# Bucket-rank computation for the edge scatter: per-column ranks built in PSUM by matmuls over double-buffered bf16 one-hots, replacing a vector scan and a row-count matmul

A Trainium2 kernel in raw Bass, reviewed for correctness before it was run.

## The reference

~~~python
import numpy as np
import jax
import jax.numpy as jnp
def _softmax(x, axis=-1):
    return jax.nn.softmax(x, axis=axis)
def _gelu(x):
    return jax.nn.gelu(x, approximate=True)
def _silu(x):
    return jax.nn.silu(x)
def _sigmoid(x):
    return jax.nn.sigmoid(x)
def _layernorm(x, axis=-1, eps=1e-05):
    m = jnp.mean(x, axis=axis, keepdims=True)
    v = jnp.var(x, axis=axis, keepdims=True)
    return (x - m) / jnp.sqrt(v + eps)
def _scatter_add(tgt, idx, src, axis=0):
    return tgt.at[idx].add(src)
def _segment_sum(src, seg, n):
    return jax.ops.segment_sum(src, seg, n)
kernel_name = 'mk_gnn_preln_d1_gnn_r32_bc9a25'
def setup_inputs(seed: int=0):
    np.random.seed(seed)
    _w = jnp.asarray
    def _rec_inputs():
        import jax
        import jax.numpy as jnp
        _gk = jax.random.key(seed)
        x = -0.0005121 + 1.001 * jax.random.normal(jax.random.fold_in(_gk, 1), (3125, 64), jnp.float32)
        _s = jax.random.randint(jax.random.fold_in(_gk, 2), (25000,), 0, 3125, jnp.int32)
        _d = jax.random.randint(jax.random.fold_in(_gk, 3), (25000,), 0, 3125, jnp.int32)
        _loop = jnp.arange(3125, dtype=jnp.int32)
        src = jnp.concatenate([_s, _d, _loop])
        dst = jnp.concatenate([_d, _s, _loop])
        _o = jnp.argsort(dst, stable=True)
        src = src[_o]
        dst = dst[_o]
        edge_attr_64 = 0.000189758 + 1.00013 * jax.random.normal(jax.random.fold_in(_gk, 12), (53125, 64), jnp.float32)
        return (x, src, dst, edge_attr_64)
    x, src, dst, edge_attr_64 = _rec_inputs()
    def _L0_gnn_setup():
        import jax, jax.numpy as jnp
        import numpy as np
        N_NODES = 50000
        N_EDGES = 25000
        IN_NODE = 64
        IN_EDGE = 64
        HIDDEN = 128
        OUT_NODE = 64
        def _linear_params(key, fan_in, fan_out):
            k1, k2 = jax.random.split(key)
            bound = 1.0 / np.sqrt(fan_in)
            W = jax.random.uniform(k1, (fan_out, fan_in), jnp.float32, -bound, bound)
            b = jax.random.uniform(k2, (fan_out,), jnp.float32, -bound, bound)
            return (W, b)
        key = jax.random.key(seed)
        ks = jax.random.split(key, 10)
        src_node_features = jax.random.normal(ks[0], (N_NODES, IN_NODE), jnp.float32)
        edge_index = jax.random.randint(ks[1], (2, N_EDGES), 0, N_NODES, dtype=jnp.int32).astype(jnp.int64)
        edge_attr = jax.random.normal(ks[2], (N_EDGES, IN_EDGE), jnp.float32)
        u = jax.random.normal(ks[3], (1, 16), jnp.float32)
        batch = jnp.zeros((N_NODES,), jnp.int64)
        W1a, b1a = _linear_params(ks[4], IN_NODE + IN_EDGE, HIDDEN)
        W1b, b1b = _linear_params(ks[5], HIDDEN, OUT_NODE)
        W2a, b2a = _linear_params(ks[6], IN_NODE + OUT_NODE, HIDDEN)
        W2b, b2b = _linear_params(ks[7], HIDDEN, OUT_NODE)
        Wr, br = _linear_params(ks[8], OUT_NODE + IN_NODE, OUT_NODE)
        return {'src_node_features': src_node_features, 'edge_index': edge_index, 'edge_attr': edge_attr, 'u': u, 'batch': batch, 'W1a': W1a, 'b1a': b1a, 'W1b': W1b, 'b1b': b1b, 'W2a': W2a, 'b2a': b2a, 'W2b': W2b, 'b2b': b2b, 'Wr': Wr, 'br': br}
    _L0_gnn_all = _L0_gnn_setup()
    _L0_gnn_in = {k: v for k, v in _L0_gnn_all.items() if k in ('u', 'W1a', 'b1a', 'W1b', 'b1b', 'W2a', 'b2a', 'W2b', 'b2b', 'Wr', 'br')}
    del _L0_gnn_all
    return {'x': x, 'src': src, 'dst': dst, 'edge_attr_64': edge_attr_64, 'L0_gnn_u': _L0_gnn_in['u'], 'L0_gnn_W1a': _L0_gnn_in['W1a'], 'L0_gnn_b1a': _L0_gnn_in['b1a'], 'L0_gnn_W1b': _L0_gnn_in['W1b'], 'L0_gnn_b1b': _L0_gnn_in['b1b'], 'L0_gnn_W2a': _L0_gnn_in['W2a'], 'L0_gnn_b2a': _L0_gnn_in['b2a'], 'L0_gnn_W2b': _L0_gnn_in['W2b'], 'L0_gnn_b2b': _L0_gnn_in['b2b'], 'L0_gnn_Wr': _L0_gnn_in['Wr'], 'L0_gnn_br': _L0_gnn_in['br']}
def reference(x, src, dst, edge_attr_64, L0_gnn_u, L0_gnn_W1a, L0_gnn_b1a, L0_gnn_W1b, L0_gnn_b1b, L0_gnn_W2a, L0_gnn_b2a, L0_gnn_W2b, L0_gnn_b2b, L0_gnn_Wr, L0_gnn_br):
    import jax
    import jax.numpy as jnp
    def _L0_gnn_ref(src_node_features, edge_index, edge_attr, u, batch, W1a, b1a, W1b, b1b, W2a, b2a, W2b, b2b, Wr, br):
        import jax, jax.numpy as jnp
        import numpy as np
        N_NODES = 50000
        N_EDGES = 25000
        IN_NODE = 64
        IN_EDGE = 64
        HIDDEN = 128
        OUT_NODE = 64
        def _linear_params(key, fan_in, fan_out):
            k1, k2 = jax.random.split(key)
            bound = 1.0 / np.sqrt(fan_in)
            W = jax.random.uniform(k1, (fan_out, fan_in), jnp.float32, -bound, bound)
            b = jax.random.uniform(k2, (fan_out,), jnp.float32, -bound, bound)
            return (W, b)
        n_nodes = src_node_features.shape[0]
        row, col = (edge_index[0], edge_index[1])
        msg = jnp.concatenate([src_node_features[col], edge_attr], axis=1)
        h = jax.nn.relu(msg @ W1a.T + b1a)
        h = h @ W1b.T + b1b
        sums = jax.ops.segment_sum(h, row, num_segments=n_nodes)
        counts = jax.ops.segment_sum(jnp.ones((h.shape[0],), h.dtype), row, num_segments=n_nodes)
        agg = sums / jnp.maximum(counts, 1.0)[:, None]
        z = jnp.concatenate([src_node_features, agg], axis=1)
        z = jax.nn.relu(z @ W2a.T + b2a)
        z = z @ W2b.T + b2b
        out = jnp.concatenate([z, src_node_features], axis=1) @ Wr.T + br
        return out
    edge_index = jnp.stack([src, dst])
    batch0 = jnp.zeros((3125,), jnp.int32)
    h = jnp.maximum(_layernorm(x, axis=-1), 0.0)
    x = x + _L0_gnn_ref(h, edge_index, edge_attr_64, L0_gnn_u, batch0, L0_gnn_W1a, L0_gnn_b1a, L0_gnn_W1b, L0_gnn_b1b, L0_gnn_W2a, L0_gnn_b2a, L0_gnn_W2b, L0_gnn_b2b, L0_gnn_Wr, L0_gnn_br)
    return x
_drawn_inputs = setup_inputs
def setup_inputs(seed=0):
    import zlib
    import numpy as np
    out = dict(_drawn_inputs(seed))
    spreads = {}
    factors = {'edge_attr_64': 8.0,
     'L0_gnn_W1a': 8.0,
     'L0_gnn_b1a': 31.231,
     'L0_gnn_W1b': 8.0,
     'L0_gnn_b1b': 60.644,
     'L0_gnn_b2a': 28.118,
     'L0_gnn_b2b': 11.325,
     'L0_gnn_br': 4.42}
    for name, (base, spread) in spreads.items():
        noise = np.random.default_rng([zlib.crc32(name.encode()), seed]).standard_normal(out[name].shape)
        drawn = base * np.exp(spread * noise) if base else spread * noise
        out[name] = jnp.asarray(drawn.astype(out[name].dtype))
    for name, factor in factors.items():
        out[name] = (out[name] * factor).astype(out[name].dtype)
    return out
~~~

## The kernel before

This version passed the check below.

Parts that the change does not touch are left out, as marked.

~~~python
import math
from contextlib import ExitStack
import concourse.bass as bass
from concourse import mybir
def gnn_layer(nc, x_chunks, x, src_cols, dst, dst_blocks, dst_cols, edges_T, w_early, w_late, out):
    f32, i32, bf16 = mybir.dt.float32, mybir.dt.int32, mybir.dt.bfloat16
    ALU, ACT, AX = mybir.AluOpType, mybir.ActivationFunctionType, mybir.AxisListType
    N, D = x.shape
    HID = 128
    EP = edges_T.shape[1]
    GE, BE, K = 1024, 512, 8
    NG, NBK, NP = EP // GE, EP // BE, EP // GE // 2
    E_REAL = 53125
    NB, BN = 25, 125
    NQ, PK = NB + 1, 2 * K
    WS, HB = 64, 256
    NW, KW = EP // HB, GE // HB
    LEAD = 26
    STEP, CARRY = N * HB // E_REAL, 17
    assert (STEP * CARRY + 1) * E_REAL == N * HB * CARRY
    def window(i, c):
        j = 2 * KW * i + c
        return STEP * j + j // CARRY - LEAD
    PAD_L, PAD_R = 32, 40
    assert window(0, 0) >= -PAD_L and window(NP - 1, KW - 1) + 2 * WS <= N + PAD_R
    MAGIC = 1.5 * 2 ** 23
    BIG = float(2 ** 18)
    EPS = 1e-5
    PAIRS = [8, 8, 6, 3, 1]
    NPH = len(PAIRS)
    STARTS = [sum(PAIRS[:ph]) for ph in range(NPH + 1)]
    assert STARTS[-1] == NP
    FIRST_GROUP = [2 * STARTS[ph] for ph in range(NPH + 1)]
# ... lines 34 to 36 left out
    C = [math.ceil((expected(ph) + 4 * math.sqrt(expected(ph))) / 128) for ph in range(NPH)]
    ROOM = [32 * math.ceil((C[ph] * 128 - expected(ph) + 4.5 * math.sqrt(expected(ph))) / 32) for ph in range(NPH)]
    LEAST = [C[ph] * 128 - ROOM[ph] for ph in range(NPH)]
    assert all(0 < ROOM[ph] <= min(256, C[ph] * 128) for ph in range(NPH))
    BEGIN = [sum(C[:ph]) * NB * 128 for ph in range(NPH)]
    SLOTS = sum(C) * NB * 128
    RW, SW = HID + 16, HID + 1
    MARK = HID
    X_PARTS = [(0, 2), (2, 9), (9, NB)]
    HALVES = [(0, 112), (112, BN)]
    CLEAR_PIECES = [(0, 7), (7, 13), (13, 19), (19, NB)]
    PAIRS_BEFORE_CLEAR = 2
    EB, DB, WB, PB = 3, 4, 2, 4
    TPR = 12
    RR = 4
    Z_BUCKETS, H_BUCKETS = 4, 4
# ... lines 53 to 64 left out
    ROUNDS_FROM, STEADY_UNTIL, A_GROUP, A_LATE_GROUP = 7, 44, 12, 24
    AFTER_PHASE = 4
# ... lines 67 to 86 left out
    def last_touch(r):
        kind, ph, b0, m = rounds[r]
        return max([q for q in range(r) if rounds[q][0] == "sum" and rounds[q][2] < b0 + m and b0 < rounds[q][2] + rounds[q][3]],
                   default=None)
    with ExitStack() as ctx:
        def sb(name, shape, dt=f32):
            return ctx.enter_context(nc.sbuf_tensor(name, shape, dt))
        def sem(name):
            return ctx.enter_context(nc.semaphore(name))
        ident = sb("ident", [128, 128])
        below = sb("below", [128, 128], bf16)
        not_below = sb("not_below", [128, 128], bf16)
        ones_row = sb("ones_row", [1, 128])
        place = sb("place", [128, 1])
        rec_mark = sb("rec_mark", [128, 1])
        marks = sb("marks", [128, BN])
        bucket_row = sb("bucket_row", [128, NQ])
        restart = sb("restart", [128, NQ, PK])
        base = sb("base", [1, NPH, NQ])
        zeros = sb("zeros", [128, 2 * RW])
        warm = sb("warm", [1, 1])
        we_in = sb("we_in", [128, HID])
        wl = sb("wl", [128, 643])
        wc = sb("wc", [HID, HID])
        w2r = sb("w2r", [HID, D])
        z_bias = sb("z_bias", [HID, 1])
        v_row = sb("v_row", [1, HID])
        w1b, w2a_r, w2a_h, w2b = (wl[0:D, k * 128:(k + 1) * 128] for k in range(4))
        wrz, br, wrh_bias = wl[0:D, 512:512 + D], wl[D:D + 1, 512:512 + D], wl[0:D + 1, 576:576 + D]
        b2b_last = wl[0:D, 642 - D:643]
# ... lines 117 to 126 left out
        starts = sb("starts", [128, 13 * CARRY])
        lane = sb("lane", [128, NP, KW])
        cols_in = sb("cols_in", [NBK, 2, HB], i32)
        block_no = sb("block_no", [NBK, 2])
        col_stat = sb("col_stat", [NBK, 6, 2])
        bad = sb("bad", [1, 16])
        flag = sb("flag", [1, 1], i32)
        src_in = sb("src_in", [128, NG, K], i32)
        srcq = sb("srcq", [128, NG, K])
        srci = sb("srci", [128, NG, K])
        mark = sb("mark", [128, NG, K])
        limit = sb("limit", [128, NG, K])
        eq = sb("eq", [128, NQ, PK])
        incl = sb("incl", [128, NQ, PK])
        slot_t = sb("slot_t", [128, NQ, PK])
        rowcnt = sb("rowcnt", [128, NQ], bf16)
        pos = sb("pos", [128, 3, PK])
        beyond = sb("beyond", [128, PB, K])
        pos_i = sb("pos_i", [128, PB, K], i32)
        region_fill = sb("region_fill", [1, NQ])
        dstb = sb("dstb", [128, DB // 2, GE], i32)
        eo = sb("eo", [128, EB, GE])
        pw = sb("pw", [128, WB, KW, HID])
        pay = sb("pay", [128, PB, K, RW])
        rows = sb("rows", [128, RR, TPR, RW])
        oh2 = sb("oh2", [128, 2, TPR, BN])
        sums = sb("sums", [BN, NB, SW])
        tot = sb("tot", [BN, 2, 3, SW])
# ... lines 155 to 160 left out
        slots_dram = nc.dram_tensor("slots_dram", (SLOTS + 128 * PB * K, RW), f32, kind="Internal").ap()
        proj_dram = nc.dram_tensor("proj_dram", (N, HID), f32, kind="Internal").ap()
        flat_rows = rows[:].rearrange("p r t w -> p (r t w)")
        node_row = flat_rows[:, 0:NB * BN]
        s_row = flat_rows[:, NB * BN:NB * BN + SW]
        pg = flat_rows[:, 3400:3400 + HID]
        s_ea = flat_rows[:, 3600:3600 + HID]
        s_miss = flat_rows[0:1, 3800:3800 + 3 * BN]
        s_onehot = pay[:].rearrange("p u k w -> p (u k w)")[:, 0:NB * BN].rearrange("p (b i) -> p b i", b=NB)
        dst_at = sb("dst_at", [128, 1], i32)
        dst_all = sb("dst_all", [128, NG * K], i32)
        bank = ctx.enter_context(nc.psum_tensor("bank", [128, 8, 512], f32))
        RANK = bank[:, 6, 0:NQ]
        names = dict(
            beyond="overflow_rows_numbered", hp="hT_margins_zeroed", sz="sums_zeroed", zero="zeros_made", pad="row_ends_set", id="identity_made", const="constants_made", v="vector_step",
            xc="x_centered", sq="squares", var="variance_made", sd="deviation", rx="relu_of_centered", h="h_made",
            hTt="h_transposed", hTe="hT_evacuated",
            lane="lanes_made", ones="ones_row_set", pw="window_projected", pc="window_copied",
            wm="weights_combined", we="combined_evacuated",
            oh="onehot_made", H="hidden_made", rl="hidden_relu", pos="slots_ready",
            rc="row_counts", rk="ranks_made", rs="ranks_read", rkd="ranks_moved_on", rkf="ranks_checked",
            bc="windows_checked", bt="check_transposed", ct="counts_transposed", bd="least_count",
            oh2="sum_onehot_made", ag="round_summed", tk="round_taken",
            xh="h_part_made", xhe="h_part_added", zh="z_h_made", zhe="z_h_evacuated",
            sb="mean_made", sT="mean_transposed", sTe="mean_T_evacuated", z="z_made", za="z_added", zr="z_relu",
            o="out_made", oe="out_added", out="out_stored", flag="flag_set")
        S = {k: sem(v) for k, v in names.items()}
# ... lines 188 to 197 left out
        L = {k: sem("slow_" + k) for k in ("dst", "ea", "pg", "H", "r", "hot", "use", "acc", "sums", "stage", "iota", "gate", "p", "pe", "pj",
# ... lines 199 to 213 left out
        ONES_EARLY = X_PARTS[0][1] * BN
# ... lines 215 to 222 left out
        NJ = len(tails)
        OUT_AT = [3, 6, NJ]
        block = ctx.enter_context(nc.Block())
        @block.sync
        def _(sp):
# ... lines 228 to 243 left out
            def load_edge_weights(u):
                sp.dma_start(pw[rest_half(u), u, :, :], w_early[WS + 1:WS + 1 + D, :].unsqueeze(1).to_broadcast((D, KW, HID))).then_inc(s_we[u], 16)
            def clear(ph, piece):
                n = ROOM[ph] // 2
                b0, b1 = CLEAR_PIECES[piece]
                per = slots_dram[BEGIN[ph]:BEGIN[ph] + NB * C[ph] * 128, :].rearrange("(b s) w -> b s w", b=NB)
                sp.dma_start(per[b0:b1, LEAST[ph]:, :].rearrange("b (p t) w -> p b (t w)", t=2),
                             zeros[0:n, :].unsqueeze(1).to_broadcast((n, b1 - b0, 2 * RW))).then_inc(s_fill[ph], 16)
            load_dst(0)
            load_edges(0)
# ... lines 254 to 259 left out
            sp.dma_start(hT[D:D + 1, ONES_EARLY:N].rearrange("o (a p) -> o a p", p=BN),
                         ones_row[:, 0:BN].unsqueeze(1).to_broadcast((1, (N - ONES_EARLY) // BN, BN))).then_inc(s_ones, 16)
            load_dst(2)
            load_edges(2)
# ... lines 264 to 316 left out
        def _(pool):
            G = nc.gpsimd
            def count(t, pattern, first, down):
                return G.iota(t, pattern=pattern, base=first, channel_multiplier=down, allow_small_or_imprecise_dtypes=True)
            G.memset(ident[:], 0.0).then_inc(S["id"], 1)
            count(place[:], [[0, 1]], 0, 1).then_inc(S["ones"], 1)
            count(starts[:].rearrange("p (a b) -> p a b", b=CARRY), [[HB, 13], [STEP, CARRY]], -LEAD, 0).then_inc(S["lane"], 1)
            pool.wait_ge(S["id"], 1)
            G.affine_select(out=ident[:], in_=ident[:], compare_op=ALU.not_equal, fill=1.0, base=0,
                            pattern=[[-1, 128]], channel_multiplier=1).then_inc(S["id"], 1)
            pool.wait_ge(S["id"], 2)
            G.memset(ones_row[:], 1.0).then_inc(S["ones"], 1)
            G.memset(hT[D:D + 1, 0:ONES_EARLY], 1.0).then_inc(S["ones"], 1)
            pool.wait_ge(S["ones"], 3)
            count(bucket_row[:], [[1, NQ]], 0, 0).then_inc(S["const"], 1)
            G.memset(restart[:], 1.0).then_inc(S["id"], 1)
            pool.wait_ge(S["id"], 3)
            G.memset(restart[:, :, 0:1], 0.0).then_inc(S["const"], 1)
            G.memset(below[:], 1.0)
            G.memset(not_below[:], 1.0)
            for ph in range(NPH):
                count(base[:, ph, 0:NB], [[C[ph] * 128, NB]], BEGIN[ph] - 1, 0)
            G.memset(base[:, :, NB:NQ], BIG).then_inc(S["id"], 1)
            pool.wait_ge(S["id"], 4)
            G.affine_select(out=below[:], in_=below[:], compare_op=ALU.is_gt, fill=0.0, base=0,
                            pattern=[[1, 128]], channel_multiplier=-1)
            G.affine_select(out=not_below[:], in_=not_below[:], compare_op=ALU.is_ge, fill=0.0, base=0,
                            pattern=[[-1, 128]], channel_multiplier=1).then_inc(S["const"], 1)
            count(beyond[:], [[128 * K, PB], [128, K]], SLOTS, 1).then_inc(S["beyond"], 1)
            count(block_no[:], [[1, 2]], 0, 2)
            count(rec_mark[:], [[0, 1]], 1, 1)
            count(marks[:], [[1, BN]], 1, 0).then_inc(S["const"], 1)
            pool.wait_ge(S["pad"], 1)
            for g in range(NG):
                u = g % PB
                if g == 2 * PAIRS_BEFORE_CLEAR:
                    pool.wait_ge(s_fill[0], 16 * len(CLEAR_PIECES))
                if g and g % 2 == 0 and g // 2 in STARTS:
                    pool.wait_ge(s_fill[STARTS.index(g // 2)], 16 * len(CLEAR_PIECES))
                pool.wait_ge(S["pos"], g + 1)
                pool.wait_ge(S["rl"], g + 1)
                for k in range(K):
                    pool.indirect_dma_start(out=slots_dram[:, :], out_offset=bass.IndirectOffsetOnAxis(ap=pos_i[:, u, k:k + 1], axis=0),
                                            in_=pay[:, u, k, :], in_offset=None, bounds_check=None).then_inc(s_sc[u], 16)
            pool.wait_ge(S["flag"], 1)
            is_bad = pool.value_load(flag[0:1, 0:1], min_val=0, max_val=1)
            with pool.If(is_bad > 0):
                G.iota(node_row.rearrange("p (b i) -> p b i", b=NB), pattern=[[1, NB], [NB, BN]], base=0, channel_multiplier=0,
                       allow_small_or_imprecise_dtypes=True).then_inc(L["iota"], 1)
                pool.wait_ge(L["pj"], 16)
                for half in range(2):
                    with pool.Fori(0, NG * K) as t:
                        pool.wait_ge(L["stage"], t + (half * NG * K + 1))
                        pool.sem_inc(L["gate"], 1)
                        pool.indirect_dma_start(out=pg, out_offset=None, in_=proj_dram,
                                                in_offset=bass.IndirectOffsetOnAxis(ap=dst_at[:, 0:1], axis=0)).then_inc(L["pg"], 16)
        @block.vector
        def _(dve):
            V = nc.vector
# ... lines 376 to 380 left out
            def center(part):
# ... lines 382 to 385 left out
                V.tensor_tensor(xc[:, b0:b1, :], xs[:, b0:b1, :], stat[:, 0, b0:b1].unsqueeze(2).to_broadcast((BN, b1 - b0, D)),
                                ALU.subtract).then_inc(S["xc"], 1)
            def variance(part):
                b0, b1 = X_PARTS[part]
                dve.wait_ge(S["sq"], part + 1)
                link(V.tensor_reduce(stat[:, 1, b0:b1], ot[:, b0:b1, :], axis=AX.X, op=ALU.add))
                V.tensor_scalar(stat[:, 1, b0:b1], stat[:, 1, b0:b1], 1.0 / D, EPS, ALU.mult, ALU.add).then_inc(S["var"], 1)
            def make_h(part):
                b0, b1 = X_PARTS[part]
# ... lines 395 to 397 left out
                V.tensor_tensor(h[:, b0:b1, :], xc[:, b0:b1, :], stat[:, 3, b0:b1].unsqueeze(2).to_broadcast((BN, b1 - b0, D)),
                                ALU.mult).then_inc(S["h"], 1)
            V.memset(zeros[:], 0.0).then_inc(S["zero"], 1)
            V.memset(hT_all[:, 0:PAD_L], 0.0)
# ... lines 402 to 405 left out
            dve.wait_ge(S["lane"], 1)
            variance(0)
            link(V.tensor_scalar(lane[:], starts[:, 0:NW].rearrange("p (i c) -> p i c", c=2 * KW)[:, :, 0:KW], place[:], None, ALU.add))
            dve.wait_ge(s_src, 16)
            link(V.tensor_scalar(srci[:], src_in[:], 1.0 / NB, 0.5 / NB - 0.5, ALU.mult, ALU.add))
            make_h(0)
            link(V.tensor_scalar(srci[:], srci[:], MAGIC, -MAGIC, ALU.add, ALU.add))
            link(V.tensor_scalar(srci[:], srci[:], float(BN - 1), None, ALU.min))
            link(V.scalar_tensor_tensor(srcq[:], srci[:], -float(NB), src_in[:], ALU.mult, ALU.add))
            def limits(ph):
                g0, g1 = FIRST_GROUP[ph], FIRST_GROUP[ph + 1]
                link(V.tensor_scalar(limit[:, g0:g1, :], srcq[:, g0:g1, :], C[ph] * 128.0, C[ph] * 128 + BEGIN[ph] - 1.0, ALU.mult, ALU.add))
            def by_bucket(a):
                return a.unsqueeze(2).to_broadcast((128, NQ, PK))
            flat = "p b k -> p (b k)"
            def ranks_a(i):
                q = srcq[:, 2 * i:2 * i + 2, :].rearrange("p g k -> p (g k)")
                link(V.tensor_tensor(eq[:], q.unsqueeze(1).to_broadcast((128, NQ, PK)), by_bucket(bucket_row[:]), ALU.is_equal))
                link(V.tensor_tensor_scan(incl[:].rearrange(flat), restart[:].rearrange(flat), eq[:].rearrange(flat), 0.0, ALU.mult, ALU.add))
                if i:
                    dve.wait_ge(S["rkd"], i)
                V.tensor_copy(rowcnt[:], incl[:, :, PK - 1]).then_inc(S["rc"], 1)
            def ranks_b(i):
                dve.wait_ge(S["rk"], i + 1)
                V.tensor_tensor(slot_t[:], incl[:], by_bucket(RANK), ALU.add).then_inc(S["rs"], 1)
                dve.wait_ge(S["rs"], i + 1)
                link(V.tensor_tensor(slot_t[:], slot_t[:], eq[:], ALU.mult))
                link(V.tensor_reduce(pos[:, 0, :], slot_t[:].rearrange("p b k -> p k b"), axis=AX.X, op=ALU.add))
                link(V.tensor_tensor(pos[:, 1, :], pos[:, 0, :], limit[:, 2 * i:2 * i + 2, :].rearrange("p g k -> p (g k)"), ALU.is_gt))
                link(V.scalar_tensor_tensor(pos[:, 2, :], pos[:, 1, :], BIG, pos[:, 0, :], ALU.mult, ALU.add))
                for g in (2 * i, 2 * i + 1):
                    u = g % PB
                    if g >= PB:
                        dve.wait_ge(s_sc[u], scatters_of(u, g))
                    V.tensor_copy(pay[:, u, :, MARK], mark[:, g, :])
                    if g == 0:
                        dve.wait_ge(S["beyond"], 1)
                    V.tensor_tensor(pos_i[:, u, :], pos[:, 2, (g % 2) * K:(g % 2 + 1) * K], beyond[:, u, :], ALU.min).then_inc(S["pos"], 1)
            def onehot(g):
                dve.wait_ge(s_dst[g % DB], 16 * (g // DB + 1))
                if g >= EB:
                    dve.wait_ge(S["H"], g - EB + 1)
                for a in range(KW):
                    p = node_half(g)
                    V.tensor_scalar(eo[p, g % EB, a * HB:(a + 1) * HB], dstb[p, g % DB // 2, a * HB:(a + 1) * HB], lane[p, g // 2, a:a + 1], None,
                                    ALU.is_equal).then_inc(S["oh"], 1)
            def hots(r):
                kind, ph, b0, m = rounds[r]
# ... lines 454 to 458 left out
                for t in range(m * C[ph]):
                    last = V.tensor_scalar(oh2[:, r % 2, t, :], marks[:], rows[:, sum_no[r] % RR, t, MARK:SW], None, ALU.is_equal)
                last.then_inc(S["oh2"], 1)
            def summed(r):
                kind, ph, b0, m = rounds[r]
                return bank[0:BN, 4 + r % 2, 0:m * SW].rearrange("p (v w) -> p v w", w=SW)
            def take(r):
# ... lines 466 to 472 left out
                    V.tensor_tensor(sums[:, b0:b0 + m, :], sums[:, b0:b0 + m, :], summed(r), ALU.add).then_inc(S["tk"], 1)
                elif kind == "h":
                    dve.wait_ge(s_xr, 16 * len(HALVES))
                    V.tensor_tensor(xr[:, b0:b0 + m, :], xr[:, b0:b0 + m, :], bank[0:BN, 4 + r % 2, 0:m * D].rearrange("p (b f) -> p b f", f=D),
                                    ALU.add).then_inc(S["tk"], 1)
                elif kind == "z":
                    V.tensor_scalar(zh[:, b0 * BN:(b0 + m) * BN], bank[:, 4 + r % 2, 0:m * BN], z_bias[:], None, ALU.add).then_inc(S["tk"], 1)
                else:
                    link(V.tensor_reduce(bad[:, 0:1], bank[0:1, 4 + r % 2, 0:NBK], axis=AX.X, op=ALU.max))
                    V.tensor_scalar(bad[:, 0:1], bad[:, 0:1], 0.5, None, ALU.is_gt).then_inc(S["tk"], 1)
            def check_ranks(ph):
                dve.wait_ge(S["rkd"], STARTS[ph + 1])
                link(V.tensor_tensor(region_fill[:], RANK[0:1, :], base[:, ph, :], ALU.subtract))
                link(V.tensor_reduce(bad[:, 2 + 2 * ph:3 + 2 * ph], region_fill[:, 0:NB], axis=AX.X, op=ALU.max))
                link(V.tensor_reduce(bad[:, 3 + 2 * ph:4 + 2 * ph], region_fill[:, 0:NB], axis=AX.X, op=ALU.min))
                link(V.tensor_scalar(bad[:, 2 + 2 * ph:3 + 2 * ph], bad[:, 2 + 2 * ph:3 + 2 * ph], C[ph] * 128 + 0.5, None, ALU.is_gt))
                V.tensor_scalar(bad[:, 3 + 2 * ph:4 + 2 * ph], bad[:, 3 + 2 * ph:4 + 2 * ph], LEAST[ph] - 0.5, None, ALU.is_lt
                                ).then_inc(S["rkf"], 1)
                dve.wait_ge(S["rkf"], ph + 1)
            def check_first_ranks():
                dve.wait_ge(S["rkd"], PAIRS_BEFORE_CLEAR)
                link(V.tensor_tensor(region_fill[:], RANK[0:1, :], base[:, 0, :], ALU.subtract))
                link(V.tensor_reduce(bad[:, 12:13], region_fill[:, 0:NB], axis=AX.X, op=ALU.max))
                link(V.tensor_scalar(bad[:, 12:13], bad[:, 12:13], LEAST[0] + 0.5, None, ALU.is_gt))
            def check_windows():
                dve.wait_ge(s_chk, 16)
                dve.wait_ge(S["const"], 4)
                first = col_stat[:, 2, :]
                V.tensor_reduce(col_stat[:, 0, :], cols_in[:], axis=AX.X, op=ALU.max)
                V.tensor_reduce(col_stat[:, 1, :], cols_in[:], axis=AX.X, op=ALU.min)
                half, upper = col_stat[:, 3, :], col_stat[:, 4, :]
                link(V.tensor_scalar(half, block_no[:], 1.0 / KW, 0.5 / KW - 0.5, ALU.mult, ALU.add))
                link(V.tensor_scalar(half, half, MAGIC, -MAGIC, ALU.add, ALU.add))
                link(V.tensor_scalar(upper, block_no[:], 0.5 / KW, 0.25 / KW - 0.5, ALU.mult, ALU.add))
                link(V.tensor_scalar(upper, upper, MAGIC, -MAGIC, ALU.add, ALU.add))
                link(V.scalar_tensor_tensor(half, upper, -2.0, half, ALU.mult, ALU.add))
                link(V.scalar_tensor_tensor(upper, half, -float(KW), block_no[:], ALU.mult, ALU.add))
                link(V.tensor_scalar(first, upper, 1.0 / CARRY, 0.5 / CARRY - 0.5, ALU.mult, ALU.add))
                link(V.tensor_scalar(first, first, MAGIC, -MAGIC, ALU.add, ALU.add))
                link(V.scalar_tensor_tensor(first, upper, float(STEP), first, ALU.mult, ALU.add))
# ... lines 513 to 517 left out
                link(V.tensor_tensor(col_stat[:, 4, :], col_stat[:, 3, :], col_stat[:, 4, :], ALU.max))
                V.tensor_reduce(col_stat[:, 5, 0:1], col_stat[:, 4, :], axis=AX.X, op=ALU.max).then_inc(S["bc"], 1)
            dve.wait_ge(S["const"], 2)
            ranks_a(0)
            for i in range(NP):
# ... lines 523 to 530 left out
                if i == 0:
# ... lines 532 to 534 left out
                    for ph in range(1, NPH):
                        limits(ph)
                    dve.wait_ge(S["const"], 4)
                    link(V.reciprocal(rec_mark[:], rec_mark[:]))
                if i == 1:
# ... lines 540 to 567 left out
            link(V.tensor_reduce(bad[:, 14:15], bad[:, 2:3 + 2 * NPH], axis=AX.X, op=ALU.max))
            V.tensor_reduce(stat[:, 0, 0:1], sums[:, :, MARK], axis=AX.X, op=ALU.min).then_inc(S["bc"], 1)
            def take_tail(q):
                r, b0, m = tails[q]
# ... lines 572 to 580 left out
                V.tensor_tensor(sbar[:, q % 2, 0:m, :], tot[:, q % 2, 0:m, 0:HID], c[:, 0:m, 2].unsqueeze(2).to_broadcast((BN, m, HID)),
                                ALU.mult).then_inc(S["sb"], 1)
            def add_z(q):
                r, b0, m = tails[q]
# ... lines 585 to 589 left out
            def add_out(q):
                r, b0, m = tails[q]
                dve.wait_ge(S["o"], q + 1)
                V.tensor_tensor(ot[:, b0:b0 + m, :], bank[0:BN, q % 2, 0:m * D].rearrange("p (v f) -> p v f", f=D),
                                xr[:, b0:b0 + m, :], ALU.add).then_inc(S["oe"], 1)
            for q in range(NJ + 3):
                if q + 1 < NJ:
                    hots(NT0 + q + 1)
                if q < NJ:
                    take_tail(q)
                if q == 1:
                    dve.wait_ge(S["ct"], 1)
                    link(V.tensor_reduce(bad[:, 1:2], bank[0:1, 6, 256:256 + BN], axis=AX.X, op=ALU.min))
                    link(V.tensor_scalar(bad[:, 1:2], bad[:, 1:2], 0.5, None, ALU.is_lt))
                    link(V.tensor_tensor(bad[:, 15:16], bad[:, 14:15], bad[:, 1:2], ALU.max))
                    link(V.tensor_tensor(bad[:, 15:16], bad[:, 15:16], bad[:, 0:1], ALU.max))
                    V.tensor_copy(flag[:], bad[:, 15:16]).then_inc(S["bd"], 1)
                if 2 <= q < NJ + 2:
                    add_z(q - 2)
                if 3 <= q:
                    add_out(q - 3)
            dve.wait_ge(S["oe"], NJ)
            dve.wait_ge(S["bd"], 1)
            dve.sem_inc(S["flag"], 1)
            dve.wait_ge(S["flag"], 1)
            is_bad = dve.value_load(flag[0:1, 0:1], min_val=0, max_val=1)
            with dve.If(is_bad > 0):
# ... lines 617 to 623 left out
                for half in range(2):
                    with dve.Fori(0, NG * K) as t:
                        dve.wait_ge(L["use"], t + (half * NG * K + 1))
                        V.tensor_copy(dst_at[:], dst_all[:, bass.ds(t, 1)]).then_inc(L["stage"], 1)
                        V.tensor_scalar(s_onehot[:].rearrange("p b i -> p (b i)"), node_row, src_flat[:, bass.ds(t, 1)], None,
                                        ALU.is_equal).then_inc(L["hot"], 1)
                    dve.wait_ge(L["use"], NG * K * (half + 1) + 1)
                    for b in range(NB):
                        last = V.tensor_copy(sums[:, b, half * 64:half * 64 + 65], slow_acc(b))
                    last.then_inc(L["sums"], 1)
                dve.wait_ge(L["sums"], 2)
                n = [1]
# ... lines 636 to 639 left out
                for b in range(NB):
# ... lines 641 to 644 left out
                    step(V.tensor_scalar(cnt[:, 0, 0, 3:4], sums[:, b, MARK:SW], 0.5, None, ALU.is_lt))
                    V.tensor_scalar(sbar[:, 0, 0, :], sums[:, b, 0:HID], cnt[:, 0, 0, 2:3], None, ALU.mult).then_inc(L["mean"], 1)
                    dve.wait_ge(L["meanT"], b + 1)
                    V.tensor_copy(s_miss[:, 0:BN], bank[0:1, 1, 0:BN])
# ... lines 649 to 654 left out
        def _(act):
            A = nc.scalar
# ... lines 657 to 664 left out
            def deviation(part):
                b0, b1 = X_PARTS[part]
                act.wait_ge(S["var"], part + 1)
                A.activation(stat[:, 2, b0:b1], stat[:, 1, b0:b1], ACT.Sqrt).then_inc(S["sd"], 1)
            def evacuate_hT(part):
                for a in range(parts_after[part - 1] if part else 0, parts_after[part]):
# ... lines 671 to 748 left out
        def _(pe):
            T = nc.tensor
            I = ident
            pe.wait_ge(S["id"], 2)
            def transpose_h(part):
                pe.wait_ge(S["h"], part + 1)
                for a in range(parts_after[part - 1] if part else 0, parts_after[part]):
# ... lines 756 to 758 left out
                    for v in range(n):
                        last = T.transpose(bank[0:D, 4 + a % 2, v * BN:(v + 1) * BN], h[:, b0 + v, :], I[0:BN, 0:BN])
                    last.then_inc(S["hTt"], 1)
            def project_windows(i):
                last_node = min(window(i, KW - 1) + 2 * WS - 1, N - 1)
# ... lines 764 to 771 left out
                for c in range(KW):
                    n0 = PAD_L + window(i, c)
                    last = T.matmul(bank[:, 7, c * HID:(c + 1) * HID], hT_all[:, n0:n0 + 2 * WS], we_in[0:D + 1, :], start=True, stop=True,
                                    skip_group_check=True)
                last.then_inc(S["pw"], 1)
            transpose_h(0)
            pe.wait_ge(s_w[0], 16)
            pe.wait_ge(S["ones"], 3)
            project_windows(0)
            def ranks_from(ph):
                if ph:
                    pe.wait_ge(S["rkf"], ph)
                T.matmul(RANK, ones_row[:], base[:, ph, :], start=True, stop=True, skip_group_check=True)
            def ranks_before(i):
                pe.wait_ge(S["rc"], i + 1)
                T.matmul(RANK, below[:], rowcnt[:], start=False, stop=True, skip_group_check=True).then_inc(S["rk"], 1)
            def ranks_on(i):
                pe.wait_ge(S["rs"], i + 1)
                T.matmul(RANK, not_below[:], rowcnt[:], start=False, stop=True, skip_group_check=True).then_inc(S["rkd"], 1)
            def hidden(g):
                u = g % EB
                if g < WB:
                    pe.wait_ge(s_we[g], 16)
                pe.wait_ge(s_ea_in[u], 16 * (g // EB + 1))
                pe.wait_ge(S["pc"], g + 1)
                if g >= 2:
                    pe.wait_ge(S["rl"], g - 1)
                for k in range(K):
                    a = k // (K // KW)
                    if k % (K // KW) == 0:
                        pe.wait_ge(S["oh"], KW * g + a + 1)
                    last = T.matmul(bank[:, 2 * (g % 2) + k // 4, (k % 4) * HID:(k % 4 + 1) * HID], eo[:, u, k * 128:(k + 1) * 128],
                                    pw[:, g % WB, a, :], start=True, stop=True, skip_group_check=True)
                last.then_inc(S["H"], 1)
            def sum_round(r):
                kind, ph, b0, m = rounds[r]
# ... lines 808 to 826 left out
                else:
                    pe.wait_ge(S["bc"], 1)
                    last = T.transpose(o[0:1, 0:NBK], col_stat[:, 5, 0:1], I[0:NBK, 0:NBK])
                last.then_inc(S["ag"], 1)
            pe.wait_ge(S["const"], 3)
            ranks_from(0)
            ranks_before(0)
            for i in range(NP):
                for g in (2 * i, 2 * i + 1):
# ... lines 836 to 849 left out
                    if g == 6:
# ... lines 851 to 856 left out
                        T.matmul(bank[0:D + 1, 4, 256:256 + D], b2b_last, wrz, start=True, stop=False, skip_group_check=True)
                        T.matmul(bank[0:D + 1, 4, 256:256 + D], I[D:D + 1, 0:D + 1], br, start=False, stop=True, skip_group_check=True).then_inc(S["wm"], 1)
                    for r in after[g]:
                        sum_round(r)
            for r in left_over:
                sum_round(r)
            def transposes(q):
# ... lines 864 to 869 left out
                for v in range(m):
                    last = T.transpose(bank[:, 7, v * BN:(v + 1) * BN], sbar[:, q % 2, v, :], I[0:BN, 0:BN])
                last.then_inc(S["sT"], 1)
            def z1(q):
                r, b0, m = tails[q]
# ... lines 875 to 877 left out
                if q >= 2:
                    pe.wait_ge(S["za"], q - 1)
                T.matmul(bank[:, 2 + q % 2, 0:m * BN], wc[:], sbarT[:, q % 2, 0:m * BN], start=True, stop=True).then_inc(S["z"], 1)
            def outs(q):
                r, b0, m = tails[q]
                pe.wait_ge(S["zr"], q + 1)
                if q >= 2:
                    pe.wait_ge(S["oe"], q - 1)
                for v in range(m):
                    last = T.matmul(bank[0:BN, q % 2, v * D:(v + 1) * D], z1T[:, q % 2, v * BN:(v + 1) * BN], w2r[:], start=True, stop=True,
                                    skip_group_check=True)
                last.then_inc(S["o"], 1)
            for q in range(NJ + 3):
                if q < NJ:
                    sum_round(NT0 + q)
                if q == 0:
                    pe.wait_ge(S["bc"], 2)
                    pe.wait_ge(S["rkf"], NPH)
                    T.transpose(bank[0:1, 6, 256:256 + BN], stat[:, 0, 0:1], I[0:BN, 0:BN]).then_inc(S["ct"], 1)
                if 1 <= q <= NJ:
                    transposes(q - 1)
                if 2 <= q <= NJ + 1:
                    z1(q - 2)
                if 3 <= q:
                    outs(q - 3)
            pe.wait_ge(S["flag"], 1)
            is_bad = pe.value_load(flag[0:1, 0:1], min_val=0, max_val=1)
            with pe.If(is_bad > 0):
                for b in range(NB):
                    if b >= 2:
                        pe.wait_ge(L["pe"], b - 1)
                    T.matmul(bank[0:BN, b % 2, 0:HID], hT[:, b * BN:(b + 1) * BN], we_in[0:D + 1, :], start=True, stop=True).then_inc(L["p"], 1)
                pe.wait_ge(L["pe"], NB)
                for half in range(2):
                    def slow_tile(t, first):
                        pe.wait_ge(L["ea"], t * 16 + (half * NG * K * 16 + 16))
                        pe.wait_ge(L["pg"], t * 16 + (half * NG * K * 16 + 16))
                        T.matmul(bank[:, 0, 0:HID], s_ea[WS:128, :], pw[WS:128, 0, 0, :], start=True, stop=False, skip_group_check=True)
                        T.matmul(bank[:, 0, 0:HID], I[:], pg, start=False, stop=True, skip_group_check=True).then_inc(L["H"], 1)
                        pe.wait_ge(L["r"], t + (half * NG * K + 1))
                        pe.wait_ge(L["hot"], t + (half * NG * K + 1))
                        for b in range(NB):
                            last = T.matmul(slow_acc(b), s_onehot[:, b, :], s_row[:, half * 64:half * 64 + 65], start=(first and b % 7 == 0),
                                            stop=False, skip_group_check=True)
                        last.then_inc(L["use"], 1)
                    if half:
                        pe.wait_ge(L["sums"], 1)
# ... lines 925 to 927 left out
                for b in range(NB):
# ... lines 929 to 932 left out
                    T.matmul(bank[:, 2, 0:BN], wc[:], sbarT[:, 0, 0:BN], start=True, stop=False, skip_group_check=True)
                    T.matmul(bank[:, 2, 0:BN], v_row[:], s_miss[:, 0:BN], start=False, stop=True, skip_group_check=True).then_inc(L["z"], 1)
                    pe.wait_ge(L["zr"], b + 1)
                    T.matmul(bank[0:BN, 3, 0:D], z1T[:, 0, 0:BN], w2r[:], start=True, stop=True).then_inc(L["o"], 1)
def kernel(**inputs):
    import numpy as np
# ... lines 939 to 943 left out
    N, D = x.shape
    E = src.shape[0]
    EP = -(-E // 2048) * 2048
# ... lines 947 to 970 left out
    for name, a in host.items():
        a = np.ascontiguousarray(a)
        arrays[f"in_{name}"] = a
        args.append(nc.dram_tensor(f"in_{name}", a.shape, mybir.dt.from_np(a.dtype), kind="ExternalInput").ap())
    args.append(nc.dram_tensor("out_0", x.shape, mybir.dt.float32, kind="ExternalOutput").ap())
# ... lines 976 to 979 left out
~~~

## The change

The slot number of every edge inside its source bucket is now assembled almost wholly on the tensor engine. The vector engine makes a bf16 one-hot of 16 edge columns by 26 buckets, plus sums over two and four columns. Matmuls with `below`, `not_below` and an all-ones matrix then accumulate an exclusive rank for each partition, column and bucket in bank 6. The scan, the restart mask and the row counts disappear, and two copies of the one-hots let the next pair be prepared while the tensor engine still finishes the previous one.

~~~diff
--- before.py
+++ after.py
@@ -100,9 +100,9 @@
         place = sb("place", [128, 1])
         rec_mark = sb("rec_mark", [128, 1])
         marks = sb("marks", [128, BN])
         bucket_row = sb("bucket_row", [128, NQ])
-        restart = sb("restart", [128, NQ, PK])
+        all_rows = sb("all_rows", [128, 128], bf16)
         base = sb("base", [1, NPH, NQ])
         zeros = sb("zeros", [128, 2 * RW])
         warm = sb("warm", [1, 1])
         we_in = sb("we_in", [128, HID])
@@ -135,12 +135,12 @@
         srcq = sb("srcq", [128, NG, K])
         srci = sb("srci", [128, NG, K])
         mark = sb("mark", [128, NG, K])
         limit = sb("limit", [128, NG, K])
-        eq = sb("eq", [128, NQ, PK])
-        incl = sb("incl", [128, NQ, PK])
-        slot_t = sb("slot_t", [128, NQ, PK])
-        rowcnt = sb("rowcnt", [128, NQ], bf16)
+        eq_all = sb("eq", [128, 2, PK, NQ], bf16)
+        twos_all = sb("twos", [128, 2, PK // 2, NQ], bf16)
+        fours_all = sb("fours", [128, 2, PK // 4, NQ], bf16)
+        slot_t = sb("slot_t", [128, PK, NQ])
         pos = sb("pos", [128, 3, PK])
         beyond = sb("beyond", [128, PB, K])
         pos_i = sb("pos_i", [128, PB, K], i32)
         region_fill = sb("region_fill", [1, NQ])
@@ -169,9 +169,9 @@
         s_onehot = pay[:].rearrange("p u k w -> p (u k w)")[:, 0:NB * BN].rearrange("p (b i) -> p b i", b=NB)
         dst_at = sb("dst_at", [128, 1], i32)
         dst_all = sb("dst_all", [128, NG * K], i32)
         bank = ctx.enter_context(nc.psum_tensor("bank", [128, 8, 512], f32))
-        RANK = bank[:, 6, 0:NQ]
+        RANK = bank[:, 6, 0:PK * NQ].rearrange("p (k b) -> p k b", b=NQ)
         names = dict(
             beyond="overflow_rows_numbered", hp="hT_margins_zeroed", sz="sums_zeroed", zero="zeros_made", pad="row_ends_set", id="identity_made", const="constants_made", v="vector_step",
             xc="x_centered", sq="squares", var="variance_made", sd="deviation", rx="relu_of_centered", h="h_made",
             hTt="h_transposed", hTe="hT_evacuated",
@@ -328,17 +328,15 @@
             G.memset(ones_row[:], 1.0).then_inc(S["ones"], 1)
             G.memset(hT[D:D + 1, 0:ONES_EARLY], 1.0).then_inc(S["ones"], 1)
             pool.wait_ge(S["ones"], 3)
             count(bucket_row[:], [[1, NQ]], 0, 0).then_inc(S["const"], 1)
-            G.memset(restart[:], 1.0).then_inc(S["id"], 1)
-            pool.wait_ge(S["id"], 3)
-            G.memset(restart[:, :, 0:1], 0.0).then_inc(S["const"], 1)
+            G.memset(all_rows[:], 1.0).then_inc(S["const"], 1)
             G.memset(below[:], 1.0)
             G.memset(not_below[:], 1.0)
             for ph in range(NPH):
-                count(base[:, ph, 0:NB], [[C[ph] * 128, NB]], BEGIN[ph] - 1, 0)
+                count(base[:, ph, 0:NB], [[C[ph] * 128, NB]], BEGIN[ph], 0)
             G.memset(base[:, :, NB:NQ], BIG).then_inc(S["id"], 1)
-            pool.wait_ge(S["id"], 4)
+            pool.wait_ge(S["id"], 3)
             G.affine_select(out=below[:], in_=below[:], compare_op=ALU.is_gt, fill=0.0, base=0,
                             pattern=[[1, 128]], channel_multiplier=-1)
             G.affine_select(out=not_below[:], in_=not_below[:], compare_op=ALU.is_ge, fill=0.0, base=0,
                             pattern=[[-1, 128]], channel_multiplier=1).then_inc(S["const"], 1)
@@ -414,24 +412,23 @@
             link(V.scalar_tensor_tensor(srcq[:], srci[:], -float(NB), src_in[:], ALU.mult, ALU.add))
             def limits(ph):
                 g0, g1 = FIRST_GROUP[ph], FIRST_GROUP[ph + 1]
                 link(V.tensor_scalar(limit[:, g0:g1, :], srcq[:, g0:g1, :], C[ph] * 128.0, C[ph] * 128 + BEGIN[ph] - 1.0, ALU.mult, ALU.add))
-            def by_bucket(a):
-                return a.unsqueeze(2).to_broadcast((128, NQ, PK))
-            flat = "p b k -> p (b k)"
             def ranks_a(i):
                 q = srcq[:, 2 * i:2 * i + 2, :].rearrange("p g k -> p (g k)")
-                link(V.tensor_tensor(eq[:], q.unsqueeze(1).to_broadcast((128, NQ, PK)), by_bucket(bucket_row[:]), ALU.is_equal))
-                link(V.tensor_tensor_scan(incl[:].rearrange(flat), restart[:].rearrange(flat), eq[:].rearrange(flat), 0.0, ALU.mult, ALU.add))
-                if i:
-                    dve.wait_ge(S["rkd"], i)
-                V.tensor_copy(rowcnt[:], incl[:, :, PK - 1]).then_inc(S["rc"], 1)
+                eq, twos, fours = eq_all[:, i % 2], twos_all[:, i % 2], fours_all[:, i % 2]
+                if i >= 2:
+                    dve.wait_ge(S["rkd"], i - 1)
+                link(V.tensor_tensor(eq, q.unsqueeze(2).to_broadcast((128, PK, NQ)), bucket_row[:].unsqueeze(1).to_broadcast((128, PK, NQ)), ALU.is_equal))
+                eq_two = eq.rearrange("p (m s) b -> p m s b", s=2)
+                link(V.tensor_tensor(twos, eq_two[:, :, 0, :], eq_two[:, :, 1, :], ALU.add))
+                twos_two = twos.rearrange("p (m s) b -> p m s b", s=2)
+                V.tensor_tensor(fours, twos_two[:, :, 0, :], twos_two[:, :, 1, :], ALU.add).then_inc(S["rc"], 1)
             def ranks_b(i):
                 dve.wait_ge(S["rk"], i + 1)
-                V.tensor_tensor(slot_t[:], incl[:], by_bucket(RANK), ALU.add).then_inc(S["rs"], 1)
+                V.tensor_tensor(slot_t[:], RANK, eq_all[:, i % 2], ALU.mult).then_inc(S["rs"], 1)
                 dve.wait_ge(S["rs"], i + 1)
-                link(V.tensor_tensor(slot_t[:], slot_t[:], eq[:], ALU.mult))
-                link(V.tensor_reduce(pos[:, 0, :], slot_t[:].rearrange("p b k -> p k b"), axis=AX.X, op=ALU.add))
+                link(V.tensor_reduce(pos[:, 0, :], slot_t[:], axis=AX.X, op=ALU.add))
                 link(V.tensor_tensor(pos[:, 1, :], pos[:, 0, :], limit[:, 2 * i:2 * i + 2, :].rearrange("p g k -> p (g k)"), ALU.is_gt))
                 link(V.scalar_tensor_tensor(pos[:, 2, :], pos[:, 1, :], BIG, pos[:, 0, :], ALU.mult, ALU.add))
                 for g in (2 * i, 2 * i + 1):
                     u = g % PB
@@ -481,18 +478,18 @@
                     link(V.tensor_reduce(bad[:, 0:1], bank[0:1, 4 + r % 2, 0:NBK], axis=AX.X, op=ALU.max))
                     V.tensor_scalar(bad[:, 0:1], bad[:, 0:1], 0.5, None, ALU.is_gt).then_inc(S["tk"], 1)
             def check_ranks(ph):
                 dve.wait_ge(S["rkd"], STARTS[ph + 1])
-                link(V.tensor_tensor(region_fill[:], RANK[0:1, :], base[:, ph, :], ALU.subtract))
+                link(V.tensor_tensor(region_fill[:], RANK[0:1, 0, :], base[:, ph, :], ALU.subtract))
                 link(V.tensor_reduce(bad[:, 2 + 2 * ph:3 + 2 * ph], region_fill[:, 0:NB], axis=AX.X, op=ALU.max))
                 link(V.tensor_reduce(bad[:, 3 + 2 * ph:4 + 2 * ph], region_fill[:, 0:NB], axis=AX.X, op=ALU.min))
                 link(V.tensor_scalar(bad[:, 2 + 2 * ph:3 + 2 * ph], bad[:, 2 + 2 * ph:3 + 2 * ph], C[ph] * 128 + 0.5, None, ALU.is_gt))
                 V.tensor_scalar(bad[:, 3 + 2 * ph:4 + 2 * ph], bad[:, 3 + 2 * ph:4 + 2 * ph], LEAST[ph] - 0.5, None, ALU.is_lt
                                 ).then_inc(S["rkf"], 1)
                 dve.wait_ge(S["rkf"], ph + 1)
             def check_first_ranks():
                 dve.wait_ge(S["rkd"], PAIRS_BEFORE_CLEAR)
-                link(V.tensor_tensor(region_fill[:], RANK[0:1, :], base[:, 0, :], ALU.subtract))
+                link(V.tensor_tensor(region_fill[:], RANK[0:1, 0, :], base[:, 0, :], ALU.subtract))
                 link(V.tensor_reduce(bad[:, 12:13], region_fill[:, 0:NB], axis=AX.X, op=ALU.max))
                 link(V.tensor_scalar(bad[:, 12:13], bad[:, 12:13], LEAST[0] + 0.5, None, ALU.is_gt))
             def check_windows():
                 dve.wait_ge(s_chk, 16)
@@ -598,9 +595,9 @@
                 if q < NJ:
                     take_tail(q)
                 if q == 1:
                     dve.wait_ge(S["ct"], 1)
-                    link(V.tensor_reduce(bad[:, 1:2], bank[0:1, 6, 256:256 + BN], axis=AX.X, op=ALU.min))
+                    link(V.tensor_reduce(bad[:, 1:2], bank[0:1, 6, 0:BN], axis=AX.X, op=ALU.min))
                     link(V.tensor_scalar(bad[:, 1:2], bad[:, 1:2], 0.5, None, ALU.is_lt))
                     link(V.tensor_tensor(bad[:, 15:16], bad[:, 14:15], bad[:, 1:2], ALU.max))
                     link(V.tensor_tensor(bad[:, 15:16], bad[:, 15:16], bad[:, 0:1], ALU.max))
                     V.tensor_copy(flag[:], bad[:, 15:16]).then_inc(S["bd"], 1)
@@ -780,15 +777,31 @@
             project_windows(0)
             def ranks_from(ph):
                 if ph:
                     pe.wait_ge(S["rkf"], ph)
-                T.matmul(RANK, ones_row[:], base[:, ph, :], start=True, stop=True, skip_group_check=True)
+                T.matmul(RANK, ones_row[:], base[:, ph, :].unsqueeze(1).to_broadcast((1, PK, NQ)), start=True, stop=True, skip_group_check=True)
+            def count_on(out, lhsT, rhs):
+                return T.matmul(out, lhsT, rhs, start=False, stop=True, skip_group_check=True)
             def ranks_before(i):
+                eq, twos, fours = eq_all[:, i % 2], twos_all[:, i % 2], fours_all[:, i % 2]
                 pe.wait_ge(S["rc"], i + 1)
-                T.matmul(RANK, below[:], rowcnt[:], start=False, stop=True, skip_group_check=True).then_inc(S["rk"], 1)
+                count_on(RANK, below[:], eq)
+                count_on(RANK.rearrange("p (m s) b -> p m s b", s=2)[:, :, 1, :], all_rows[:], eq.rearrange("p (m s) b -> p m s b", s=2)[:, :, 0, :])
+                count_on(RANK.rearrange("p (f t s) b -> p f t s b", t=2, s=2)[:, :, 1, :, :], all_rows[:],
+                         twos.rearrange("p (f t) b -> p f t b", t=2)[:, :, 0, :].unsqueeze(2).to_broadcast((128, PK // 4, 2, NQ)))
+                for f in range(PK // 4 - 1):
+                    last = count_on(RANK[:, 4 * f + 4:PK, :], all_rows[:], fours[:, f:f + 1, :].to_broadcast((128, PK - 4 * f - 4, NQ)))
+                last.then_inc(S["rk"], 1)
             def ranks_on(i):
+                eq, twos, fours = eq_all[:, i % 2], twos_all[:, i % 2], fours_all[:, i % 2]
                 pe.wait_ge(S["rs"], i + 1)
-                T.matmul(RANK, not_below[:], rowcnt[:], start=False, stop=True, skip_group_check=True).then_inc(S["rkd"], 1)
+                count_on(RANK, not_below[:], eq)
+                count_on(RANK.rearrange("p (m s) b -> p m s b", s=2)[:, :, 0, :], all_rows[:], eq.rearrange("p (m s) b -> p m s b", s=2)[:, :, 1, :])
+                count_on(RANK.rearrange("p (f t s) b -> p f t s b", t=2, s=2)[:, :, 0, :, :], all_rows[:],
+                         twos.rearrange("p (f t) b -> p f t b", t=2)[:, :, 1, :].unsqueeze(2).to_broadcast((128, PK // 4, 2, NQ)))
+                for f in range(1, PK // 4):
+                    last = count_on(RANK[:, 0:4 * f, :], all_rows[:], fours[:, f:f + 1, :].to_broadcast((128, 4 * f, NQ)))
+                last.then_inc(S["rkd"], 1)
             def hidden(g):
                 u = g % EB
                 if g < WB:
                     pe.wait_ge(s_we[g], 16)
@@ -892,9 +905,9 @@
                     sum_round(NT0 + q)
                 if q == 0:
                     pe.wait_ge(S["bc"], 2)
                     pe.wait_ge(S["rkf"], NPH)
-                    T.transpose(bank[0:1, 6, 256:256 + BN], stat[:, 0, 0:1], I[0:BN, 0:BN]).then_inc(S["ct"], 1)
+                    T.transpose(bank[0:1, 6, 0:BN], stat[:, 0, 0:1], I[0:BN, 0:BN]).then_inc(S["ct"], 1)
                 if 1 <= q <= NJ:
                     transposes(q - 1)
                 if 2 <= q <= NJ + 1:
                     z1(q - 2)
~~~

## The check

The check is the build for the chip, then a run in the instruction-level simulator with its race detector on. The run must end, and the outputs must be finite and agree with the reference within bounds. The ways it can end:

A. it passes
B. a data race: two accesses to the same memory (SBUF, PSUM or DRAM) that nothing orders, a PSUM bank conflict among them
C. a semaphore race: a wait that different increments can meet, or an increment or clear that is not ordered with a wait and can change what the wait sees
D. deadlock or hang: instructions wait on each other for ever, whether the build finds the cycle, the simulator stops, or the run times out
E. NaN or inf turns up in an output or on the way
F. wrong values: finite, but they differ from the reference by more than the check allows
G. a read of memory that was never written or still holds another tile's data, or an access out of bounds
H. the build refuses the kernel: no space, an operand or instruction that the hardware rules do not allow, or a check of the builder such as low-precision accumulation
I. the chip stops the program with an error

## The review, before the run

**Rank algebra.** Column k is written as 4f+2t+s.
- `ranks_before` adds `below` on the same column. It adds `eq` of s=0 to s=1, `twos` of t=0 to t=1, and `fours[f]` to columns 4f+4..15 for f=0..2. That counts every earlier column once, plus the lower partitions of the same column.
- `ranks_on` adds `not_below`, s=1 into s=0, t=1 into t=0, and `fours[f]` into columns 0..4f-1 for f=1..3. Together they count all 16 columns on all 128 rows, so each RANK entry ends at base plus the running total.

The old rank was inclusive over `BEGIN[ph] - 1`; the new one is exclusive over `BEGIN[ph]`. The first slot, the comparison against `limit` and `region_fill` therefore keep their meaning. Order inside a bucket becomes column-major, but the set of slots used after each pair is unchanged. The `LEAST` check before the clear still holds.

**PSUM bank 6.** RANK takes 16·26 = 416 fp32 columns, within 512. `ranks_from` uses `start=True` over all 416 columns and 128 partitions, so every later `start=False` accumulates on written data.

The DVE read in `ranks_b` sits between `rk` and `rs`. `ranks_on` waits for `rs`. `check_ranks` waits for `rkd`, and the next `ranks_from` waits for `rkf`.

The final transpose moved to columns 0:125, on top of RANK. It is behind `pe.wait_ge(S["rkf"], NPH)`, which follows the last RANK read. Its reader moved to the same columns.

**Double-buffered one-hots.** `ranks_a(i)` waits for `rkd >= i-1` before its first write. The last matmul of `ranks_on(i-2)` raises `rkd` to i-1, and PE completes in order, so all reads of half i%2 are finished. The DVE read of `eq` in `ranks_b(i-2)` lies earlier on that same chain through `rs`. The `eq` and `twos` writes are linked and `fours` carries `rc`, so PE sees all three.

**Weaker wait.** The old wait was `rkd >= i`. No DVE increment changes its place among the vector instructions, so DVE-to-PE ordering is as before. That covers `check_first_ranks` against `ranks_before(2)`. `ranks_on(i-1)` must precede `ranks_before(i)` in PE order, or the old version would have deadlocked. The waits are only relaxed, so no new cycle arises from them.

**Pool constants.** `const` still counts 1 `bucket_row`, 2 `all_rows`, 3 `not_below`, 4 `marks`. `id` now ends at 3, and the pool's own wait was lowered to 3. PE asks only for `id` 2 in the visible code. PE waits for `const` 3 before any use of `all_rows`, `below` or `base`. In-order completion on that engine was already relied on for `below`.

**Shapes and build.** Output and moving shapes agree: 8×26, 4×2×26, and 12, 8 or 4 columns by 26. The widest pattern has three free dimensions, in the `twos` matmul with its zero step in the middle. No visible earlier matmul has a moving operand of that form, so this place deserves the least trust. Per the Trainium skill's SBUF page, partitions come from dim 0 and later dims are plain element steps; a zero step breaks no rule given there. SBUF use falls.

**DVE operands.** `tensor_tensor(slot_t, RANK, eq)` has one PSUM input. The bf16 adds are elementwise, not reductions.

**Numerics.** One-hots and sums up to 4 are exact in bf16. RANK stays near 2^18 at most, exact in fp32. Multiplying by the one-hot and summing 26 terms leaves a single nonzero term. The 123 padded edges fall in bucket 25 with base BIG and still go past `limit`.

**Left over.** Hidden lines could use a removed name, wait for `id` 4, or touch bank 6 above column 25. Nothing visible suggests it.

A 0.89, B 0.03, C 0.01, D 0.015, E 0.005, F 0.015, G 0.01, H 0.02, I 0.005

Forecast: A.

## The result

The version passed the check. It also gave the right result on a Trainium2 chip.

## An earlier try

An earlier version of this change failed with a data race:

~~~text
RaceCondition: Single-core race (core 0)
WRITE(slots_dram) without proper synchronization with prior op WRITE(slots_dram) that updates regions_cleared_0 to 32, but this WRITE only waited on regions_cleared_0 >= 0. Both are SDMA packets (numbered per (queue, engine) ring, over the whole run, in the order their producers registered them): prior is packets on HWDGE queue of SP (qSPDynamicHW) engines 0,1,2,3,4,5,6,7,8,9,10,11,12,13,14,15 (#18 on engine 0); current is packet #0 on SWDGE queue 0 (qPoolDynamic) engine 0: different DMA queues, and nothing but a waited semaphore orders packets across queues. Remedy: wait the earlier DMA's sem [cut]
Prior Instruction I-72 :  SP DMACopy out=[dt.float32@slots_dram_set+847872:[[288, 128], [110592, 6], [1, 288]]] in=[dt.float32@zeros_set:[[288, 128], [0, 6], [1, 288]]] queue=qSPDynamicHW mode=Copy oob_is_err=True cce_op=AluOpType.bypass single_packet=False ant_dge_precooked=True  update:S[regions_cleared_0]+=16
[cut]
~~~

From that version to this one:

~~~diff
--- before.py
+++ after.py
@@ -327,19 +327,19 @@
             pool.wait_ge(S["id"], 2)
             G.memset(ones_row[:], 1.0).then_inc(S["ones"], 1)
             G.memset(hT[D:D + 1, 0:ONES_EARLY], 1.0).then_inc(S["ones"], 1)
             pool.wait_ge(S["ones"], 3)
             count(bucket_row[:], [[1, NQ]], 0, 0).then_inc(S["const"], 1)
             G.memset(all_rows[:], 1.0).then_inc(S["const"], 1)
             G.memset(below[:], 1.0)
             G.memset(not_below[:], 1.0)
             for ph in range(NPH):
-                count(base[:, ph, 0:NB], [[C[ph] * 128, NB]], BEGIN[ph] - 1, 0)
+                count(base[:, ph, 0:NB], [[C[ph] * 128, NB]], BEGIN[ph], 0)
             G.memset(base[:, :, NB:NQ], BIG).then_inc(S["id"], 1)
             pool.wait_ge(S["id"], 3)
             G.affine_select(out=below[:], in_=below[:], compare_op=ALU.is_gt, fill=0.0, base=0,
                             pattern=[[1, 128]], channel_multiplier=-1)
             G.affine_select(out=not_below[:], in_=not_below[:], compare_op=ALU.is_ge, fill=0.0, base=0,
                             pattern=[[-1, 128]], channel_multiplier=1).then_inc(S["const"], 1)
             count(beyond[:], [[128 * K, PB], [128, K]], SLOTS, 1).then_inc(S["beyond"], 1)
             count(block_no[:], [[1, 2]], 0, 2)
             count(rec_mark[:], [[0, 1]], 1, 1)
~~~

## Why

**Where each bucket starts.** The old code took the slot from `incl`, a scan in which an edge counts itself, over `BEGIN[ph] - 1`. The new matmuls count only earlier edges. `below` was built with `compare_op=ALU.is_gt`, so it holds strictly lower partitions, and the `all_rows` matmuls of `ranks_before` bring only earlier columns. The rank is now exclusive, so the base line must drop its `- 1`: `[[C[ph] * 128, NB]], BEGIN[ph], 0)`.

The earlier try decides this point, because the printed difference to the passing version is that one line. Its message gives the numbers.
- The stride of 110592 floats, over rows of `RW` = 144, is 768 slots per bucket, so C[0] is 6.
- The offset 847872 is slot 5888 = 7·768 + 512. The clear therefore covers slots 512 to 767 of buckets 7 to 12, the second entry of `CLEAR_PIECES`, which fits the semaphore going to 32.
- With the extra `- 1`, the first edge of bucket 8 goes to slot 6143, which is slot 767 of bucket 7. That lies inside this clear. Buckets 9 to 13 do the same with their predecessors.
- Groups 0 to 3 scatter before `if g == 2 * PAIRS_BEFORE_CLEAR` waits on `s_fill[0]`. Inside the regions they stay clear of that DMA only while each slot lies below `LEAST[0]`, here 512, of a region. Hence "only waited on regions_cleared_0 >= 0".

The kernel's rank guards cannot see this slip. `region_fill` is RANK minus `base`, so a shifted base cancels. By the code, bucket 0's first edge would have gone to row -1, and edges would have landed in another bucket's region. The run stopped at the race, so neither the row -1 nor a wrong output was seen.

**The count itself.** With column 4f+2t+s, `ranks_before` adds the one before it (s), the two before (t) and the fours before (f = 0..2). `ranks_on` adds `not_below` on the column itself and all later columns. Each entry then holds base plus the total of the phase's pairs so far. A wrong range, such as starting the second loop over `fours` at 0 in place of 1, would count columns wrongly or leave an empty slice. Not run.

**One-hot halves.** `ranks_a(i)` writes half i%2 after `dve.wait_ge(S["rkd"], i - 1)`. That value comes from the last matmul of `ranks_on(i-2)`, the last PE reader of the half. The vector read in `ranks_b(i-2)` is before it through `rs`. It is not the sole order here: the old waits show that `ranks_b(i-1)` precedes `ranks_a(i)` on the vector engine and `ranks_on(i-2)` precedes `ranks_before(i-1)` on PE, so the wait for `rk` at i in `ranks_b(i-1)` already follows those matmuls. A weaker `rkd` wait was not run.

**Bank 6.** `RANK` covers 16·26 = 416 of 512 columns, and `ranks_from` opens all of them with `start=True` on 128 partitions. The vector read lies between `rk` and `rs`. The late transpose now overlaps RANK, and `pe.wait_ge(S["rkf"], NPH)` puts it after the last check has read RANK. The old columns 256 to 380 would have needed the same order.

**Exactness.** One-hots and their sums up to 4 are exact in bf16. Ranks of about 2^18 are exact in fp32, and at most one term of the 26 in the reduction is nonzero.

**Not settled.** The place of `ranks_on` and `check_first_ranks` among the other instructions is in lines left out. The pass supports it, but no run removed one of these waits. How much time the change saves is not shown.

## On a chip

This version also gave the right result on a Trainium2 chip, so the build and the values hold there for the inputs of that run. The quadrant-wide `has_written` bits that the Trainium skill's page on PSUM describes do no harm here, since every RANK matmul writes all 128 partitions. Whether other inputs or timings would expose anything is not shown.

## The review in hindsight

The forecast was right, and the decisive step was the one on base and rank together: "The old rank was inclusive over `BEGIN[ph] - 1`; the new one is exclusive over `BEGIN[ph]`." The earlier try failed on exactly that pairing. The review tied it to the clear as well, with "The `LEAST` check before the clear still holds".

It did not say how the slip would show, or that `region_fill` subtracts `base` and so could not report it. Only the unwaited scatters of the first four groups beside the clear made it visible in the earlier try.

The argument that `ranks_on(i-1)` precedes `ranks_before(i)` on PE was sound. Under the old wait `rkd >= i`, the opposite order would have left PE waiting for `rc`, behind which the needed `rkd` increment stood.

The place named as deserving least trust, the zero-step `twos` operand with three free dimensions, gave no trouble in the build, the simulator or the chip run.

## What to carry to other kernels

When a running count changes from inclusive to exclusive, recheck every constant added to it, and work out the first and last address of one region with real numbers. A guard that subtracts the same base from the result does not see a shifted base. Where writes are allowed before a clear because they stay in another part of the region, an index wrong by one can turn into a data race between DMA queues. Behind a clear issued from SP, as here, a completion semaphore that was waited on is the only thing that orders the other queue's writes.
